# A change to a kernel

A Trainium2 kernel in raw Bass. Each change is traced through the code before it is run; then its result is given, and at the end why.

## The inputs

The reference program's inputs, by name, type and shape:

~~~text
x: float32 [8, 128, 512]
ctx_4096: float32 [8, 128, 512]
pos_BxS2: int32 [8, 128]
mask_BxSxS2_ik0: int32 [8, 128, 128]
mask_1x1xSxS2_ff0: float32 [1, 1, 128, 128]
mask_SxS2_bk0: bool [128, 128]
g_xattn: float32 [4]
g_ffn: float32 [4]
L0_xattn_Wq: float32 [512, 4096]
L0_xattn_Wk: float32 [512, 1024]
L0_xattn_Wv: float32 [512, 1024]
L0_xattn_Wo: float32 [4096, 512]
L0_ffn_base_W: float32 [512, 512]
L0_ffn_gate_W: float32 [28, 512]
L0_ffn_lora_A: float32 [28, 8, 512]
L0_ffn_lora_B: float32 [28, 512, 8]
L1_xattn_q_proj_w: float32 [4096, 512]
L1_xattn_k_proj_w: float32 [1024, 512]
L1_xattn_v_proj_w: float32 [1024, 512]
L1_xattn_o_proj_w: float32 [512, 4096]
L1_xattn_q_norm_w: float32 [128]
L1_xattn_k_norm_w: float32 [128]
L1_ffn_qweight: int32 [512, 512]
L1_ffn_scales: float32 [8192, 1]
L1_ffn_zeros: float32 [8192, 1]
L1_ffn_bias: float32 [512]
L2_xattn_w_q: float32 [512, 512]
L2_xattn_w_k: float32 [128, 512]
L2_xattn_w_v: float32 [128, 512]
L2_xattn_w_out: float32 [512, 512]
L2_ffn_gate_w: float32 [16, 512]
L2_ffn_w_gate_up: float32 [16, 256, 512]
L2_ffn_w_down: float32 [16, 512, 128]
L2_ffn_shared_w_gate_up: float32 [1024, 512]
L2_ffn_shared_w_down: float32 [512, 512]
L3_xattn_Wq: float32 [4096, 512]
L3_xattn_Wk: float32 [1024, 512]
L3_xattn_Wv: float32 [1024, 512]
L3_xattn_Wo: float32 [512, 4096]
L3_xattn_q_norm_w: float32 [128]
L3_xattn_k_norm_w: float32 [128]
L3_ffn_gate_w: float32 [8, 512]
L3_ffn_gate_b: float32 [8]
L3_ffn_expert_w: float32 [8, 512, 512]
L3_ffn_expert_b: float32 [8, 512]
~~~

## The kernel

This version passes the check below. Parts that the changes do not touch are left out, as marked.

~~~python
from collections import defaultdict
from contextlib import ExitStack
import numpy as np
import concourse.bass as bass
from concourse import mybir
F32 = mybir.dt.float32
F32R = mybir.dt.float32r
I32 = mybir.dt.int32
U8 = mybir.dt.uint8
I8 = mybir.dt.int8
ALU = mybir.AluOpType
ACT = mybir.ActivationFunctionType
AX = mybir.AxisListType.X
P = 128
NB = 8
T = NB * P
D = 512
CH = D // P
G = 8
R = 4
HG = R * P
PIECE = 1024
HALF = PIECE // 2
SLOTS = 9
RAWS = 2
EPS = 1e-5
MASKED = -1e9
FMIN = float(np.finfo(np.float32).min)
MAX_POS, THETA = 512, 10000.0
# ... lines 30 to 35 stand in the diff
LANDING = 0.4
FAR = -3.0e38
KINDS = ("rope", "norm", "plain", "norm")
class Signal:
    def __init__(self, sem, by=1):
        self.sem, self.by, self.made, self.numbers, self.counting = sem, by, 0, {}, True
    def of(self, key):
        return self.sem, self.by * (self.numbers.get(key, 0) if self.counting else self.numbers[key])
    def now(self, key):
        self.made += 1
        if self.counting:
            self.numbers[key] = self.made
        assert self.numbers[key] == self.made, key
        return self.sem, self.by
class Counting:
    def issue(self, *args, **more):
        return self
    wait_ge = then_inc = dma_start = indirect_dma_start = memset = matmul = transpose = activation = issue
    tensor_tensor = tensor_scalar = scalar_tensor_tensor = tensor_copy = tensor_reduce = reciprocal = issue
    bn_stats = bn_aggr = issue
class Schedule:
    def __init__(self, sublayers):
        self.events = defaultdict(list)
        self.steady = set()
        self.plan, self.landing, self.asked = [], [], 0
        self.items, self.slot_of, self.ready = [], {}, defaultdict(list)
        self.slot_free = [(s, None, -1) for s in range(SLOTS)]
# ... lines 63 to 69 stand in the diff
        self.events[i].append((order, len(self.events[i]), name, args, needs, frees))
    def need(self, rows, i, order, kind="float"):
        numbers = [self.asked + m for m in range(len(rows))]
        self.asked += len(rows)
        self.plan.extend((i, order, n, half, kind, row) for n, row in zip(numbers, rows)
                         for half in range(2 if kind in ("float", "quantised") else 1))
        return numbers
    def norm(self, i, stage, b, late=False):
# ... lines 78 to 80 left out
    def parts(self, i, order, name, b, count, **more):
        places = [(i, order)] + [(i + 1, later) for later in (6, 12, 22, 28, 34, 44, 48, 54, 61)]
        for part, (j, place) in enumerate(places[:count]):
# ... lines 84 to 87 left out
        units = [(g, b) for b in range(NB) for g in range(G)] if plain else [(g, b) for g in range(G) for b in range(NB)]
        self.first[layer], self.units[layer] = first, units
# ... lines 90 to 127 left out
        self.weights0 = low + out
# ... lines 129 to 135 left out
    def ffn1(self, done_at, _):
        self.weights1 = self.need(range(2), done_at[0] + 1, 67, "quantised")
        self.at(done_at[0], 1, "fill_pick")
        for b, i in enumerate(done_at):
            self.norm(i, "ffn1", b)
            self.at(i + 1, 67, "ffn1", b, needs=self.weights1,
                    frees=[(n, "ffn1", b, i + 1.7) for n in self.weights1] if b == NB - 1 else ())
        return [i + 2 for i in done_at]
    def ffn2(self, done_at, base):
# ... lines 145 to 147 left out
        first, experts = done_at[-1], SHARED_TILES + E2
        self.steps2 = [(e + j, half) for e in range(0, experts, 2) for half in range(2) for j in range(2)]
        for e in range(0, experts, 2):
            i, row = first + 2 * e, base + 3 * (e // 2)
            self.weights2.append(self.need([row], i, 74) + self.need([row + 1], i + 1, 74) + self.need([row + 2], i + 1, 75))
        for n, (e, half) in enumerate(self.steps2):
            up, down = self.weights2[e // 2][e % 2], self.weights2[e // 2][2]
            self.at(first + n, 74, "up", n, needs=[up], frees=[(up, "gate_up", (n, 1), first + n + 0.7)] if half else ())
# ... lines 156 to 180 stand in the diff
        first, row, done_at = 1, 0, [0] * NB
        for s in range(sublayers):
            layer = s // 2
            if s % 2 == 0:
                plain = KINDS[layer] == "plain"
                place = [b * G if plain else b for b in range(NB)]
                if s:
                    first = max(first + G * NB, *(done_at[b] + 1 - place[b] for b in range(NB)))
                for b in range(NB):
                    i = max(done_at[b], first + place[b] - 2) if s else first + place[b] - 1
                    self.norm(i, f"attn{layer}", b, plain and b > 1)
                done_at = self.attention(layer, first, row)
# ... lines 193 to 202 stand in the diff
            sources = 2 if kind == "quantised" else 1
            if self.raw_left < sources:
                return
            raws = [(self.raw_next + m) % RAWS for m in range(sources)]
# ... lines 207 to 219 left out
        item = self.landing[0]
# ... lines 221 to 243 left out
        end = max(self.events)
# ... lines 245 to 260 left out
def build(nc, io, out, sublayers=8):
    with ExitStack() as ctx:
        def sb(name, shape, dt=F32):
            return ctx.enter_context(nc.sbuf_tensor(name, shape, dt))
        def pb(name, width):
            return ctx.enter_context(nc.psum_tensor(name, [P, width], F32))
        signals = []
        def signal(name, by=1):
            signals.append(Signal(ctx.enter_context(nc.semaphore(name)), by))
            return signals[-1]
# ... lines 271 to 277 stand in the diff
        qT = [sb(f"qT_{k}", [P, HG], F32R) for k in "hl"]
        kT = [sb(f"kT_{k}", [P, P], F32R) for k in "hl"]
        v = [sb(f"v_{k}", [P, VSLOTS, P], F32R) for k in "hl"]
        spare = [sb(f"spare_{k}", [P, 2 * P], F32R) for k in "hl"]
        hsT = [m[0:HL // 2, :] for m in spare]
        vall = [m[:, 0:P] for m in spare]
        S = sb("S", [P, 2, HG])
        W = sb("W", [P, 2, HG])
# ... lines 286 to 293 stand in the diff
        xn = sb("xn", [P, 2, D])
        raw = sb("raw", [P, RAWS, HALF])
        routers = [sb(f"routers_{k}", [P, CH * (E2 + E3)], F32R) for k in "hl"]
        bias = sb("bias", [LO_ROW + E3 + 1, D], F32R)
        pick1 = spare[1][0:LO_ROW + E3 + 1, P:2 * P]
        choiceT = spare[0][0:LO_ROW + E3 + 1, P:2 * P]
        gates = sb("gates", [P, 8])
        comb = sb("comb", [P, NB, E2])
# ... lines 302 to 309 left out
        mv = sb("mv", [P, 2, 2])
        rstd = sb("rstd", [P, 2, 2])
        ss = sb("ss", [P, 8])
        rn = sb("rn", [P, 2, 8])
        nmx = sb("nmx", [P, 2, R])
        den = sb("den", [P, 2, R])
        rden = sb("rden", [P, 2, R])
# ... lines 317 to 323 stand in the diff
        B_sc = pb("B_sc", 512)
        B_pt = pb("B_pt", 512)
        B_oT = pb("B_oT", 512)
        B_out = pb("B_out", 512)
        qkv, qk_turned, scored, p_turned, pv, attn_out = (
# ... lines 329 to 338 stand in the diff
            signal(n) for n in ("const", "stat", "normed_x", "xnT_lo", "dequant", "v_lo", "summed", "normed", "roped_v",
                                "qT_lo", "kT_lo"))
        sc_read, masked, maxed, rden_done, pT_lo, oT_lo, x_add, mask2_made = (
            signal(n) for n in ("sc_read", "masked", "maxed", "rden", "pT_lo", "oT_lo", "x_add", "mask2"))
        route, low_read, low_gap, low_scaled, hsT_lo, pick_made, route_max, comb_made, silu, act_made, act_lo = (
# ... lines 344 to 362 stand in the diff
            return KINDS[layer], g, b, at % 2, at % VSLOTS
        def owner(layer, u):
            return (layer, u - u % G) if KINDS[layer] == "plain" else (layer, u)
        def scores_bank(kind, k):
            return (B_out, "out") if kind == "plain" and k else (B_sc, "sc")
        def halves(item):
            n, half, row = item["piece"], item["half"], item["row"]
            if item["kind"] in ("float", "quantised"):
                return [m[:, plan.slot_of[n], half * HALF:(half + 1) * HALF] for m in ring]
            if item["kind"] == "ctx":
                return [m[:, :, cols(row)] for m in ctxT]
            return [m[:, :] for m in routers]
        def landing_place(item):
# ... lines 376 to 384 stand in the diff
            read = {}
            def bank_free(*names):
                for name in names:
                    if name in read:
                        pe.wait_ge(*read[name])
            def piece(n):
                for i in plan.ready[n]:
                    pe.wait_ge(*piece_lo[plan.items[i]["engine"]].of(i))
                return tuple(m[:, plan.slot_of[n], :] for m in ring)
            def products(dst, pairs, more=()):
                steps = [s for (ah, al), (bh, bl) in pairs for s in ((ah, bh), (ah, bl), (al, bh))] + list(more)
                for n, (a, b) in enumerate(steps):
                    last = pe.matmul(dst, a, b, start=n == 0, stop=n == len(steps) - 1)
                return last
            def xn_cols(c, b):
                return tuple(m[:, c, cols(b)] for m in xnT)
            def ctx_cols(c, b):
                return tuple(m[:, c, cols(b)] for m in ctxT)
# ... lines 403 to 413 stand in the diff
                kind, g, b, k, vs = unit(layer, u)
                if kind == "plain" and g:
                    return
# ... lines 417 to 422 left out
                for i in plan.ready[plan.ctx[b]]:
                    pe.wait_ge(*piece_lo[plan.items[i]["engine"]].of(i))
# ... lines 425 to 534 left out
            def down(n):
# ... lines 536 to 539 left out
                for j in range(HB):
                    bank, name = banks2[j]
# ... lines 542 to 544 left out
            def route3(b, part):
# ... lines 546 to 548 left out
            def turn_choice(b):
                pe.wait_ge(*chosen.of(b))
                bank_free("pt")
                pe.transpose(B_pt[0:LO_ROW + E3 + 1, 0:P], choice, ident[:, :]).then_inc(*choice_turned.now(b))
                read["pt"] = choiceT_made.of(b)
            def add_bias(b):
                pe.wait_ge(*choiceT_made.of(b))
# ... lines 556 to 574 stand in the diff
        def scalar_program(act):
            v_reader, sq_reader, W_reader, qT_reader, oT_reader, pT_reader, spare_reader = {}, [], {}, [], [], [], []
            def copy(dst, src, scale=1.0):
                return act.activation(dst, src, ACT.Copy, scale=scale)
            def load_x(b):
                act.dma_start(X[:, b, :], io["x"][b]).then_inc(*x_in[b].now(0))
            def load_small(name, dst, src):
                act.dma_start(dst, src).then_inc(*small[name].now(0))
            def rows(vec):
# ... lines 584 to 711 left out
            def up(n):
                k = n % 2
                bank = (B_qkv, B_qkT)[k]
# ... lines 715 to 717 left out
                else:
                    act.wait_ge(*exped.of((2, len(plan.units[2]) - 1)))
                act.activation(S[:, k, :], bank[:, 0:512], ACT.Tanh, scale=0.5).then_inc(*tanh2.now(n))
# ... lines 721 to 724 left out
                copy(acts[k][0][:, :], S[:, k, :]).then_inc(*act_hi.now(n))
                reader[:] = [down_done.of((n, HB - 1))]
                W_reader[k] = [act_made.of(n)]
# ... lines 728 to 737 stand in the diff
        def vector_program(dve):
            S_reader = {}
            def sub(dst, a, b):
                return dve.tensor_tensor(dst, a, b, ALU.subtract)
# ... lines 742 to 744 left out
            def stepped(ins):
                ins.then_inc(*route.now(route.made))
            def prologue():
                dve.wait_ge(*small["mask0"].of(0))
# ... lines 749 to 760 left out
            def ln_stats(stage, b):
# ... lines 762 to 764 left out
                else:
                    dve.wait_ge(*x_in[b].of(0))
                if stat.made:
                    dve.wait_ge(stat.sem, stat.made)
                dve.bn_stats(st6[:, :], X[:, b, :]).then_inc(*stat.now(("part", stage, b)))
                dve.wait_ge(*stat.of(("part", stage, b)))
                if normed_x.made > 1:
                    dve.wait_ge(normed_x.sem, normed_x.made - 1)
                dve.bn_aggr(mv[:, k, :], st6[:, :]).then_inc(*stat.now((stage, b)))
            def ln_apply(stage, b):
                k = ln_place[stage, b]
# ... lines 776 to 782 stand in the diff
                sub(xnT[1][:, :, cols(b)], B_pt[:, :].rearrange("p (c t) -> p c t", c=CH), f32(xnT[0][:, :, cols(b)])
                    ).then_inc(*xnT_lo.now((stage, b)))
            def split(i):
                item = plan.items[i]
                src = landing_place(item)
                if item["kind"] == "quantised":
                    dve.wait_ge(*landed[item["raws"][0]].of(i))
                    dve.wait_ge(*landed[item["raws"][1]].of(i))
                    dve.tensor_tensor(src, src.bitcast(I32), raw[:, item["raws"][1], :], ALU.subtract
                                      ).then_inc(*dequant.now(("shift", i)))
                    dve.wait_ge(*dequant.of(("shift", i)))
                    dve.wait_ge(*scales_in.of(i))
                    dve.tensor_tensor(src, src, scales[item["half"]], ALU.mult).then_inc(*dequant.now(("scale", i)))
                if item["engine"] == "dve":
                    hi, lo = halves(item)
                    dve.wait_ge(*piece_hi.of(i))
                    sub(lo, src, f32(hi)).then_inc(*piece_lo["dve"].now(i))
            def project(layer, u):
# ... lines 801 to 899 left out
            def add_to_x(b, bank, factor, key):
                if b in x_last:
                    dve.wait_ge(*x_last[b])
                dve.scalar_tensor_tensor(out=X[:, b, :], in0=bank[:, :], scalar=factor, in1=X[:, b, :], op0=ALU.mult,
                                         op1=ALU.add).then_inc(*x_add.now(key))
                x_last[b] = x_add.of(key)
# ... lines 906 to 1044 left out
            def route3(b, part):
                if part == 0:
                    dve.wait_ge(*logits.of(("ffn3", b)))
                    dve.wait_ge(*small["gate_b"].of(0))
                    then()
                    dve.tensor_tensor(rt[:, 4, 0:E3], B_sc[:, 0:E3], gate_b[:, :], ALU.add).then_inc(*logits_read.now(b))
                    dve.wait_ge(*logits_read.of(b))
                    softmax("ffn3", b, rt[:, 1, 0:E3], rt[:, 4, 0:E3], E3)
                if part == 1:
                    first_max_a(r1[:, 3:4], rt[:, 1, 0:E3], E3)
                if part == 2:
# ... lines 1056 to 1063 stand in the diff
                    then()
                    dve.tensor_copy(choice[:, LO_ROW:LO_ROW + E3], rt[:, 2, 0:E3]).then_inc(*chosen.now(b))
            def turn_choice(b):
                dve.wait_ge(*choice_turned.of(b))
                if b:
                    dve.wait_ge(*biased.of(b - 1))
                dve.tensor_copy(choiceT, B_pt[0:LO_ROW + E3 + 1, 0:P]).then_inc(*choiceT_made.now(b))
# ... lines 1071 to 1088 stand in the diff
        def pool_program(pool):
            v_reader = {}
            def prologue():
                pool.memset(pw[:, :], -0.5).then_inc(*pw_made.now(0))
                pool.wait_ge(*small["pos"].of(0))
                for b in range(NB):
                    pool.indirect_dma_start(out=tables[:, b, :], out_offset=None, in_=io["rope"],
                                            in_offset=bass.IndirectOffsetOnAxis(ap=pos[:, b:b + 1], axis=0)
                                            ).then_inc(*rope_in[b].now(0))
                pool.wait_ge(*pw_made.of(0))
            def ln_stats(stage, b):
# ... lines 1100 to 1111 left out
            def project(layer, u):
# ... lines 1113 to 1130 left out
                else:
# ... lines 1132 to 1138 left out
                    pool.tensor_tensor(v[1][:, vs, :], f32(vall[1]), tables[:, g, :], ALU.mult
                                       ).then_inc(*v_group.now((layer, u)))
                if kind != "plain":
                    v_reader[vs] = pv.of((layer, u))
            def normalise_p(layer, u):
                k = unit(layer, u)[3]
                W3 = W[:, k, :].rearrange("p (r k) -> p r k", r=R)
# ... lines 1146 to 1153 stand in the diff
        def sync_program(sync):
            def raw_free(item, m):
                if item["before"][m] is None:
                    return
                before = plan.items[item["before"][m]]
                if before["kind"] == "quantised" and item["raws"][m] == before["raws"][1]:
                    sync.wait_ge(*dequant.of(("scale", before["id"])))
                else:
                    sync.wait_ge(*piece_lo[before["engine"]].of(before["id"]))
            def load(i):
                item = plan.items[i]
                kind, row, part = item["kind"], item["row"], cols(item["half"], HALF)
                k = item["raws"][0]
                raw_free(item, 0)
                if kind == "quantised":
# ... lines 1169 to 1174 left out
                    else:
                        sync.wait_ge(*roped_v.of((0, len(plan.units[0]) - 1)))
                    sync.dma_start(scales[item["half"]], io["scales"][row][:, part]).then_inc(*scales_in.now(i))
                elif kind == "routers":
                    sync.dma_start(raw[:, k, 0:CH * (E2 + E3)], io["routers"]).then_inc(*landed[k].now(i))
                elif kind == "ctx":
                    sync.dma_start(raw[:, k, :], io["ctxT"][row]).then_inc(*landed[k].now(i))
                else:
                    sync.dma_start(raw[:, k, :], io["pieces"][row][:, part]).then_inc(*landed[k].now(i))
            def fill_tables():
# ... lines 1185 to 1198 stand in the diff
        ln_place = {args: n % 2 for n, args in enumerate(args for name, args in plan.order if name == "ln_stats")}
        for program in (tensor_program, scalar_program, vector_program, pool_program, sync_program):
            program(Counting())
# ... lines 1202 to 1210 left out
def _chunks(w):
    return w.reshape(CH, P, -1).transpose(1, 0, 2)
def _two(w):
    return [w[:, 0:2].reshape(P, PIECE), w[:, 2:4].reshape(P, PIECE)]
# ... lines 1215 to 1231 left out
def _layout(i):
    pieces = _big(i["L0_xattn_Wq"], i["L0_xattn_Wk"], i["L0_xattn_Wv"], i["L0_xattn_Wo"])
# ... lines 1234 to 1245 left out
    gu += [w.T for w in i["L2_ffn_w_gate_up"]]
    dn = [sdn[:, k * P:(k + 1) * P].T for k in range(SHARED_TILES)] + [w.T for w in i["L2_ffn_w_down"]]
    for e in range(0, SHARED_TILES + E2, 2):
# ... lines 1249 to 1256 stand in the diff
    groups = np.arange(P) // hd
    def grouped(z):
# ... lines 1259 to 1264 stand in the diff
        "quant": np.stack(_two(_chunks(i["L1_ffn_qweight"].T))),
        "zeros": grouped(i["L1_ffn_zeros"]),
        "scales": grouped(i["L1_ffn_scales"]),
# ... lines 1268 to 1289 left out
    io = {n[3:]: nc.dram_tensor(n, a.shape, mybir.dt.from_np(a.dtype), kind="ExternalInput").ap() for n, a in arrays.items()}
# ... lines 1291 to 1295 left out
~~~

## The check

Each version is built for the chip and then run in the instruction-level simulator with its race detector on. The run must end, and the outputs must be finite and agree with the reference within bounds. A version can fail by a data race, a semaphore race, a deadlock, NaN or inf, wrong values, a read of memory that it has not written, or a refusal by the build. The simulator fills memory that was never written with NaN and refuses most reads of bytes that still belong to an earlier tile. The race detector takes semaphore waits and drains, with what follows from them, as order. Queue order serves between TensorE's matmuls and transposes, except in the row-tile case below; on another engine it does not order a compute instruction's write after an earlier compute instruction's read, whatever the distance. It also counts as data races, when nothing orders them, two engines on one PSUM bank and 32-partition quadrant, reads included; two matmuls from different row tiles of one tiling mode into one bank and quadrant; and two Pool instructions in which different Q7 cores both read or both write the same 16 partitions, the cores being counted from each operand's start partition. A wait on an engine's compute instruction covers its earlier compute instructions. Most reads of SBUF or PSUM bytes last written under another tensor's name are refused, padding included.

## Change 1, to the kernel above

~~~diff
--- before.py
+++ after.py
@@ -30,6 +30,9 @@
 E0, RANK, LORA_SCALE = 28, 8, 2.0
 E2, SHARED_TILES = 16, 4
 E3 = 8
+TILES3 = T // P + E3 - 1
+SLOT_ROWS = E3 * T + T
+CLEAR = 512
 LO_ROW = 32
 HL = E0 * RANK
 VSLOTS = 6
@@ -63,7 +66,7 @@
         self.raw_next, self.raw_left, self.raw_by = 0, RAWS, [None] * RAWS
         self.order = []
         self.first, self.units, self.five, self.tables = {}, {}, {}, {}
-        self.ctx, self.weights0, self.weights1, self.weights2, self.weights3 = {}, [], [], [], []
+        self.ctx, self.weights0, self.weights1, self.weights2 = {}, [], [], []
         self.lay_out(sublayers)
         self.run()
     def at(self, i, order, name, *args, needs=(), frees=()):
@@ -156,25 +159,26 @@
             self.at(first + n + 1, 75, "down", n, needs=[down],
                     frees=[(down, "down", (n, NB // 2 - 1), first + n + 1.7)] if half and e % 2 else ())
         return [first + len(self.steps2) - 1 + b for b in range(NB)]
-    def ffn3(self, done_at, base):
+    def ffn3(self, done_at, _):
         for b, i in enumerate(done_at):
             self.norm(i, "ffn3", b)
             self.parts(i + 1, 72, "route3", b, 4, needs=[self.routers])
+            self.at(i + 2, 62, "rank3", b)
             self.at(i + 3, 3, "turn_choice", b)
+            self.at(i + 2, 64, "slots3", b)
+            self.at(i + 3, 24, "scatter3", b)
             self.at(i + 3, 40, "add_bias", b)
         self.at(done_at[0], 1, "clear_choice")
-        first = max(done_at[b] + 2 - b for b in range(NB))
-        for e in range(0, E3, 2):
-            for j in range(2):
-                row = base + 2 * (e + j)
-                self.weights3.append(self.need([row, row + 1], first + e // 2 * NB, 74 + j))
-            for b in range(NB):
-                i = first + e // 2 * NB + b
-                for j in range(2):
-                    w = self.weights3[e + j]
-                    self.at(i, 74 + j, "expert", e + j, b, needs=w,
-                            frees=[(n, "ffn3", (e + j, b), i + 0.7) for n in w] if b == NB - 1 else ())
-        return [first + (E3 // 2 - 1) * NB + b for b in range(NB)]
+        first = done_at[-1] + 4
+        self.at(first, 0, "table3")
+        for t in range(TILES3):
+            self.at(first + 1 + max(0, t - 2), 10, "fetch3", t)
+            self.at(first + 1 + t, 15, "turn3", t)
+            self.at(first + 1 + t, 20, "split3", t)
+            self.at(first + 2 + t, 35, "tile3", t)
+        for b in range(NB):
+            self.at(first + TILES3 + 3, b, "collect3", b)
+        return [first + TILES3 + 3] * NB
     def lay_out(self, sublayers):
         self.ctx = {b: self.need([b], 1 + b, 70.5, "ctx")[0] for b in range(NB)}
         self.routers = self.need([0], 40, 0, "routers")[0]
@@ -193,10 +197,14 @@
                 row += 5 if plain else 5 * G
             else:
                 done_at = (self.ffn0, self.ffn1, self.ffn2, self.ffn3)[layer](done_at, row)
-                row += (4, 0, 3 * (SHARED_TILES + E2) // 2, 2 * E3)[layer]
+                row += (4, 0, 3 * (SHARED_TILES + E2) // 2, 0)[layer]
         self.plan.sort(key=lambda x: x[:4])
         for b in range(1, NB):
             self.at(max(0, b - 2), 1, "load_x", b)
+        if 3 in self.first:
+            for n in range(SLOT_ROWS // CLEAR):
+                self.at(self.first[1] + 8 + 2 * n, 47, "clear_slots", n)
+            self.at(self.first[3] + 8, 0, "fill_dispatch3")
     def fetch(self, now):
         while self.plan:
             _, _, n, half, kind, row = self.plan[0]
@@ -271,7 +279,6 @@
         plan = Schedule(sublayers)
         X = sb("X", [P, NB, D])
         xnT = [sb(f"xnT_{k}", [P, CH, T], F32R) for k in "hl"]
-        ctxT = [sb(f"ctxT_{k}", [P, CH, T], F32R) for k in "hl"]
         ring = [sb(f"ring_{k}", [P, SLOTS, PIECE], F32R) for k in "hl"]
         qk = sb("qk", [P, (R + 1) * P])
         sq = sb("sq", [P, (R + 1) * P])
@@ -286,8 +293,6 @@
         pT = [sb(f"pT_{k}", [P, HG], F32R) for k in "hl"]
         oT = [sb(f"oT_{k}", [P, HG], F32R) for k in "hl"]
         tables = sb("tables", [P, NB, P])
-        mask0 = [sb("mask0_keep", [P, NB, P], I8), sb("mask0_minus", [P, NB, P], I8)]
-        mask2 = mask0[0][:, :, :].rearrange("p b k -> p (b k)").bitcast(F32)[:, 0:P]
         mask13 = sb("mask13", [P, P])
         mask2u = sb("mask2u", [P, P], U8)
         ident = sb("ident", [P, P])
@@ -317,7 +322,40 @@
         rt = sb("rt", [P, 8, E0])
         r1 = sb("r1", [P, 16])
         hs = sb("hs", [P, 2, HL])
+        with ExitStack() as until_last_layer:
+            def early(name, shape, dt):
+                return until_last_layer.enter_context(nc.sbuf_tensor(name, shape, dt))
+            ctxT = [early(f"ctxT_{k}", [P, CH, T], F32R) for k in "hl"]
+            mask0 = [early("mask0_keep", [P, NB, P], I8), early("mask0_minus", [P, NB, P], I8)]
+            mask2 = mask0[0][:, :, :].rearrange("p b k -> p (b k)").bitcast(F32)[:, 0:P]
+        raw3 = sb("raw3", [P, 3, CH * D])
+        y3 = sb("y3", [P, 4, D])
+        before3, ones3 = sb("before3", [P, P], F32R), sb("ones3", [P, P], F32R)
+        onehot3, count3 = sb("onehot3", [P, NB, E3], F32R), sb("count3", [P, NB + 1, E3], F32R)
         choice = hs[:, 0, 0:LO_ROW + E3 + 1]
+        def f32(ap):
+            return ap.bitcast(F32)
+        def cols(n, width=P):
+            return slice(n * width, (n + 1) * width)
+        dispatch = tables[:, :, :].rearrange("p a n -> p (a n)")
+        def places(start, *shape, dt=F32):
+            size = int(np.prod(shape))
+            ap = dispatch[:, start:start + size].bitcast(dt) if dt != F32 else dispatch[:, start:start + size]
+            return ap.rearrange("p (a n) -> p a n", a=shape[0]) if len(shape) == 2 else ap
+        DISPATCH3 = 2 * P + 80 + 2 * TILES3 + 1
+        both3 = places(0, 2 * P)
+        region3, steps3, upto3 = places(256, E3), places(264, NB), places(272, E3, E3)
+        tile_rows3, lane3, tile_no3 = places(336, TILES3), places(351, 1), places(352, TILES3)
+        slot3, slot3_i = places(528, NB), places(536, NB, dt=I32)
+        y_row3, y_row3_i = places(544, NB), places(552, NB, dt=I32)
+        tiles3, end3, coef3, shift3 = places(560, E3), places(568, E3), places(576, E3), places(584, E3)
+        expert3, row3 = places(592, TILES3), places(608, TILES3)
+        weight3_i, row3_i = places(624, TILES3, dt=I32), places(640, TILES3, dt=I32)
+        work3, past3 = places(656, TILES3, E3), places(784, TILES3, E3 - 1)
+        rows3 = [m[:, k, :] for m in (S, W) for k in range(2)]
+        collected3 = [raw3[:, b // CH, cols(b % CH, D)] for b in range(NB)]
+        slots_x = nc.dram_tensor("slots_x", (SLOT_ROWS, D), F32).ap()
+        slots_y = nc.dram_tensor("slots_y", (TILES3 * P, D), F32).ap()
         scales = [tables[:, :, :].rearrange("p a n -> p (a n)")[:, h * HALF:(h + 1) * HALF] for h in range(2)]
         B_qkv = pb("B_qkv", 1024)
         B_qkT = pb("B_qkT", 1024)
@@ -329,10 +367,13 @@
             signal(n) for n in ("qkv", "qk_turned", "scored", "p_turned", "pv", "attn_out"))
         ln_turned, low_done, low_turned, ffn0_done, ffn1_done, logits, gate_up, down_done = (
             signal(n) for n in ("ln_turned", "low", "low_turned", "ffn0", "ffn1", "logits", "gate_up", "down"))
-        choice_turned, biased, ffn3_done = (signal(n) for n in ("choice_turned", "biased", "ffn3"))
+        choice_turned, biased, ranked, counted, rows_turned, tile_done = (
+            signal(n) for n in ("choice_turned", "biased", "ranked", "counted", "rows_turned", "tile_done"))
         tanhed, xnT_hi, piece_hi, v_hi, qk_copied, squared, qT_hi, kT_hi, exped, pT_hi, oT_hi = (
             signal(n) for n in ("tanhed", "xnT_hi", "piece_hi", "v_hi", "qk_copied", "squared", "qT_hi", "kT_hi", "exped",
                                 "pT_hi", "oT_hi"))
+        rows_hi, weight_hi = signal("rows_hi"), signal("weight_hi")
+        y_copied = {"act": signal("y_copied_act"), "dve": signal("y_copied_dve")}
         low_copied, gap_exp, route_exp, hsT_hi, tanh2, act_hi = (
             signal(n) for n in ("low_copied", "gap_exp", "route_exp", "hsT_hi", "tanh2", "act_hi"))
         const, stat, normed_x, xnT_lo, dequant, v_lo, summed, normed, roped_v, qT_lo, kT_lo = (
@@ -344,19 +385,23 @@
             signal(n) for n in ("route", "low_read", "low_gap", "low_scaled", "hsT_lo", "pick", "route_max", "comb", "silu",
                                 "act", "act_lo"))
         logits_read, chosen, choiceT_made = (signal(n) for n in ("logits_read", "chosen", "choiceT"))
+        onehot_made, slot_made, tabled, rows_lo = (signal(n) for n in ("onehot", "slot", "tabled", "rows_lo"))
+        weight_lo = {"dve": signal("weight_lo_dve"), "pool": signal("weight_lo_pool")}
         variance, rstd_done, mean_square, rms, roped, v_group, probs, pw_made = (
             signal(n) for n in ("variance", "rstd", "mean_square", "rms", "roped", "v_group", "probs", "pw"))
         piece_lo = {"dve": signal("piece_lo_dve"), "pool": signal("piece_lo_pool")}
         rope_in = [signal(f"rope{b}", 16) for b in range(NB)]
         landed = [signal(f"landed{k}", 16) for k in range(RAWS)]
+        cleared, dispatch_in = signal("cleared", 16), signal("dispatch_in", 16)
+        y_stored = [signal(f"y_stored{k}", 16) for k in range(4)]
+        scattered = [signal(f"scattered{b}", 16) for b in range(4)]
+        rows_in = [signal(f"rows_in{k}", 16) for k in range(4)]
+        weight_in = [signal(f"weight_in{k}", 16) for k in range(3)]
+        y_in = [signal(f"y_in{b}", 16) for b in range(NB)]
         scales_in, cols_in, stored = signal("scales_in", 16), signal("cols_in", 16), signal("stored", 16)
         x_in = [signal(f"x_in{b}", 16) for b in range(NB)]
         small = {n: signal(f"{n}_in", 16) for n in ("ident", "g_xattn", "g_ffn", "pos", "mask0", "mask13", "mask2", "norm_w0",
                                                     "norm_w1", "norm_w2", "norm_w3", "groupmask", "gate_b", "rev", "bias")}
-        def f32(ap):
-            return ap.bitcast(F32)
-        def cols(n, width=P):
-            return slice(n * width, (n + 1) * width)
         def unit(layer, u):
             g, b = plan.units[layer][u]
             at = plan.first[layer] + u
@@ -376,9 +421,17 @@
             src = raw[:, item["raws"][0], 0:CH * (E2 + E3) if item["kind"] == "routers" else HALF]
             return src.rearrange("p (c t) -> p c t", c=CH) if item["kind"] == "ctx" else src
         freed_by = {"qkv": qkv, "attn_out": attn_out, "low": low_done, "ffn0": ffn0_done, "ffn1": ffn1_done,
-                    "gate_up": gate_up, "down": down_done, "ffn3": ffn3_done}
+                    "gate_up": gate_up, "down": down_done}
         banks2 = [(B_out, "out"), (B_sc, "sc"), (B_pt, "pt"), (B_oT, "oT")]
-        banks3 = [(B_out, "out"), (B_oT, "oT"), (B_qkv[:, 0:D], "qkv"), (B_qkv[:, D:2 * D], "qkv second")]
+        def normed_rows(stage, b):
+            if stage == "ffn3" and b % 4 > 1:
+                return raw[:, b % 2, :]
+            return xn[:, ln_place[stage, b], :]
+        turn_banks3, banks3 = [(B_pt, "pt"), (B_sc, "sc")], [(B_out, "out"), (B_oT, "oT")]
+        def y_by(t):
+            return ("act", "dve")[t % 2]
+        def weight3(t):
+            return [m[:, 2 * (t % 4):2 * (t % 4) + 2, :].rearrange("p s n -> p (s n)") for m in ring]
         acts = [pT, oT]
         HB, HH = NB // 2, HL // 2
         def tensor_program(pe):
@@ -403,11 +456,10 @@
             def two(w0, w1, c, width=D):
                 return tuple(m[:, cols(c % 2, width)] for m in (w0, w1)[c // 2])
             def ln_turn(stage, b):
-                k = ln_place[stage, b]
                 pe.wait_ge(*normed_x.of((stage, b)))
                 bank_free("pt")
                 for c in range(CH):
-                    t = pe.transpose(B_pt[:, cols(c)], xn[:, k, cols(c)], ident[:, :])
+                    t = pe.transpose(B_pt[:, cols(c)], normed_rows(stage, b)[:, cols(c)], ident[:, :])
                 t.then_inc(*ln_turned.now((stage, b)))
                 read["pt"] = xnT_lo.of((stage, b))
             def project(layer, u):
@@ -556,19 +608,41 @@
                 bank_free("oT")
                 pe.matmul(B_oT[:, :], choiceT, bias[:, :], start=True, stop=True).then_inc(*biased.now(b))
                 read["oT"] = x_add.of(("bias3", b))
-            def expert(e, b):
-                w0, w1 = (piece(n) for n in plan.weights3[e])
-                if e == 0 and b == 0 and "qkv" in read:
-                    read["qkv second"] = read["qkv"]
-                bank, name = banks3[(2 * b + e % 2) % 4]
+            def rank3(b):
+                pe.wait_ge(*onehot_made.of(b))
+                bank_free("sc")
+                pe.matmul(B_sc[:, 0:E3], before3[:, :], onehot3[:, b, :], start=True, stop=False)
+                pe.matmul(B_sc[:, 0:E3], ones3[:, :], count3[:, b, :], start=False, stop=True).then_inc(*ranked.now(b))
+                read["sc"] = slot_made.of(("read", b))
+            def table3():
+                pe.wait_ge(*onehot_made.of(("count", NB - 1)))
+                bank_free("oT")
+                pe.matmul(B_oT[:, 0:E3], ones3[:, :], count3[:, NB, :], start=True, stop=True).then_inc(*counted.now(0))
+                read["oT"] = tabled.of("steps")
+            def turn3(t):
+                bank, name = turn_banks3[t % 2]
+                pe.wait_ge(*rows_in[t % 4].of(t))
                 bank_free(name)
-                products(bank[:, :], [(xn_cols(c, b), two(w0, w1, c)) for c in range(CH)]).then_inc(*ffn3_done.now((e, b)))
-                read[name] = x_add.of(("ffn3", e, b))
+                for c in range(CH):
+                    n = pe.transpose(bank[:, cols(c)], rows3[t % 4][:, cols(c)], ident[:, :])
+                n.then_inc(*rows_turned.now(t))
+                read[name] = rows_lo.of(t)
+            def tile3(t):
+                bank, name = banks3[t % 2]
+                pe.wait_ge(*rows_lo.of(t))
+                for by in ("pool", "dve"):
+                    pe.wait_ge(*weight_lo[by].of(t))
+                bank_free(name)
+                w = weight3(t)
+                products(bank[:, :], [(xn_cols(c, t % NB), tuple(m[:, cols(c, D)] for m in w)) for c in range(CH)]
+                         ).then_inc(*tile_done.now(t))
+                read[name] = y_copied[y_by(t)].of(t)
             pe.wait_ge(*small["ident"].of(0))
             parts = {"ln_turn": ln_turn, "project": project, "turn_q": turn_q, "split_k": split_k, "scores": scores,
                      "turn_p": turn_p, "times_v": times_v, "attn_out": output, "low": low, "turn_low": turn_low,
                      "ffn0": ffn0, "ffn1": ffn1, "route2": route2, "up": up, "down": down, "route3": route3,
-                     "turn_choice": turn_choice, "add_bias": add_bias, "expert": expert}
+                     "turn_choice": turn_choice, "add_bias": add_bias, "rank3": rank3, "table3": table3, "turn3": turn3,
+                     "tile3": tile3}
             for name, args in plan.order:
                 if name in parts:
                     parts[name](*args)
@@ -728,10 +802,30 @@
             def route3(b, part):
                 if part == 0:
                     softmax("ffn3", b, E3, rt[:, 4, 0:E3])
+            def turn3(t):
+                act.wait_ge(*rows_turned.of(t))
+                if t >= NB:
+                    act.wait_ge(*tile_done.of(t - NB))
+                copy(xnT[0][:, :, cols(t % NB)], turn_banks3[t % 2][0][:, :].rearrange("p (c t) -> p c t", c=CH)
+                     ).then_inc(*rows_hi.now(t))
+            def split3(t):
+                act.wait_ge(*weight_in[t % 3].of(t))
+                if t > 3:
+                    act.wait_ge(*tile_done.of(t - 4))
+                for half in range(2):
+                    part = cols(half, 2 * D)
+                    copy(weight3(t)[0][:, part], raw3[:, t % 3, part]).then_inc(*weight_hi.now((t, half)))
+            def tile3(t):
+                if y_by(t) == "act":
+                    act.wait_ge(*tile_done.of(t))
+                    if t > 3:
+                        act.wait_ge(*y_stored[t % 4].of(t - 4))
+                    copy(y3[:, t % 4, :], banks3[t % 2][0][:, :]).then_inc(*y_copied["act"].now(t))
             prologue()
             parts = {"load_x": load_x, "ln_turn": ln_turn, "split": split, "project": project, "turn_q": turn_q,
                      "split_k": split_k, "scores": scores, "exp": exp, "turn_p": turn_p, "times_v": times_v, "low": low,
-                     "turn_low": turn_low, "route2": route2, "up": up, "route3": route3}
+                     "turn_low": turn_low, "route2": route2, "up": up, "route3": route3, "turn3": turn3, "split3": split3,
+                     "tile3": tile3}
             for name, args in plan.order:
                 if name in parts:
                     parts[name](*args)
@@ -776,7 +870,12 @@
                 dve.wait_ge(*rstd_done.of((stage, b)))
                 if ln_turned.numbers and normed_x.made > 1:
                     dve.wait_ge(ln_turned.sem, normed_x.made - 1)
-                dve.tensor_scalar(xn[:, k, :], X[:, b, :], mv[:, k, 0:1], rstd[:, k, 1:2], ALU.subtract, ALU.mult
+                if stage == "ffn3" and b > 3:
+                    dve.wait_ge(*scattered[b % 4].of(b - 4))
+                elif stage == "ffn3" and b > 1:
+                    last = [item for item in plan.items if b % 2 in item["raws"]][-1]
+                    dve.wait_ge(*piece_lo[last["engine"]].of(last["id"]))
+                dve.tensor_scalar(normed_rows(stage, b), X[:, b, :], mv[:, k, 0:1], rstd[:, k, 1:2], ALU.subtract, ALU.mult
                                   ).then_inc(*normed_x.now((stage, b)))
             def ln_turn(stage, b):
                 dve.wait_ge(*xnT_hi.of((stage, b)))
@@ -1056,8 +1155,15 @@
                     first_max_b(rt[:, 2, 0:E3], E3)
                 if part == 3:
                     then()
-                    dve.tensor_scalar(comb[:, b, 0:E3], rt[:, 2, 0:E3], gates[:, 7:8], None, ALU.mult
-                                      ).then_inc(*comb_made.now(("ffn3", b)))
+                    if b == 0:
+                        dve.wait_ge(*dispatch_in.of(0))
+                        dve.tensor_copy(before3[:, :], both3[:, 0:P])
+                        dve.tensor_copy(ones3[:, :], both3[:, P:2 * P])
+                        dve.tensor_scalar(count3[:, 0, :], region3, 0.0, None, ALU.mult).then_inc(*onehot_made.now("zero"))
+                    dve.tensor_copy(onehot3[:, b, :], rt[:, 2, 0:E3]).then_inc(*onehot_made.now(b))
+                    dve.wait_ge(*onehot_made.of(b))
+                    dve.tensor_tensor(count3[:, b + 1, :], f32(count3[:, b, :]), f32(onehot3[:, b, :]), ALU.add
+                                      ).then_inc(*onehot_made.now(("count", b)))
                     if b:
                         dve.wait_ge(*choice_turned.of(b - 1))
                     stepped(dve.tensor_copy(choice[:, 0:E3], rt[:, 2, 0:E3]))
@@ -1071,18 +1177,86 @@
             def add_bias(b):
                 dve.wait_ge(*biased.of(b))
                 add_to_x(b, B_oT, gates[:, 7:8], ("bias3", b))
-            def expert(e, b):
-                dve.wait_ge(*ffn3_done.of((e, b)))
-                if e == 0:
-                    dve.wait_ge(*comb_made.of(("ffn3", b)))
-                add_to_x(b, banks3[(2 * b + e % 2) % 4][0], comb[:, b, e:e + 1], ("ffn3", e, b))
+            def slots3(b):
+                dve.wait_ge(*ranked.of(b))
+                if b:
+                    dve.wait_ge(*slot_made.of(("sum", b - 1)))
+                dve.tensor_tensor(work3[:, 0, :], B_sc[:, 0:E3], region3, ALU.add).then_inc(*slot_made.now(("read", b)))
+                dve.wait_ge(*slot_made.of(("read", b)))
+                dve.tensor_tensor(work3[:, 1, :], work3[:, 0, :], f32(onehot3[:, b, :]), ALU.mult
+                                  ).then_inc(*slot_made.now(("pick", b)))
+                dve.wait_ge(*slot_made.of(("pick", b)))
+                dve.tensor_reduce(slot3[:, b:b + 1], work3[:, 1, :], AX, ALU.add).then_inc(*slot_made.now(("sum", b)))
+                dve.wait_ge(*slot_made.of(("sum", b)))
+                dve.tensor_copy(slot3_i[:, b:b + 1], slot3[:, b:b + 1]).then_inc(*slot_made.now(b))
+            def table3():
+                def per_tile(ap, n):
+                    return ap.unsqueeze(1).to_broadcast([P, TILES3, n])
+                counts = work3[:, 0:E3, :]
+                dve.wait_ge(*counted.of(0))
+                dve.tensor_tensor(counts, B_oT[:, 0:E3].unsqueeze(2).to_broadcast([P, E3, NB]),
+                                  steps3.unsqueeze(1).to_broadcast([P, E3, NB]), ALU.is_gt).then_inc(*tabled.now("steps"))
+                dve.wait_ge(*tabled.of("steps"))
+                dve.tensor_reduce(tiles3, counts, AX, ALU.add).then_inc(*tabled.now("tiles"))
+                dve.wait_ge(*tabled.of("tiles"))
+                dve.tensor_tensor(counts, upto3, tiles3.unsqueeze(1).to_broadcast([P, E3, E3]), ALU.mult
+                                  ).then_inc(*tabled.now("upto"))
+                dve.tensor_scalar(coef3, tiles3, -float(P), float(T), ALU.mult, ALU.add).then_inc(*tabled.now("coef"))
+                dve.wait_ge(*tabled.of("upto"))
+                dve.tensor_reduce(end3, counts, AX, ALU.add).then_inc(*tabled.now("end"))
+                dve.wait_ge(*tabled.of("end"))
+                dve.tensor_tensor(past3, per_tile(end3[:, 0:E3 - 1], E3 - 1),
+                                  tile_no3.unsqueeze(2).to_broadcast([P, TILES3, E3 - 1]), ALU.is_le
+                                  ).then_inc(*tabled.now("past"))
+                dve.wait_ge(*tabled.of("past"))
+                dve.tensor_tensor(work3[:, :, 0:E3 - 1], past3, per_tile(coef3[:, 0:E3 - 1], E3 - 1), ALU.mult
+                                  ).then_inc(*tabled.now("jumps"))
+                dve.tensor_reduce(expert3, past3, AX, ALU.add).then_inc(*tabled.now("expert"))
+                dve.wait_ge(*tabled.of("jumps"))
+                dve.tensor_reduce(row3, work3[:, :, 0:E3 - 1], AX, ALU.add).then_inc(*tabled.now("jump"))
+                dve.wait_ge(*tabled.of("expert"))
+                dve.tensor_scalar(weight3_i, expert3, float(P), lane3, ALU.mult, ALU.add).then_inc(*tabled.now("weights"))
+                dve.wait_ge(*tabled.of("jump"))
+                dve.tensor_tensor(row3_i, row3, tile_rows3, ALU.add).then_inc(*tabled.now("rows"))
+                dve.tensor_tensor(shift3, end3, tiles3, ALU.subtract).then_inc(*tabled.now("start"))
+                dve.wait_ge(*tabled.of("start"))
+                dve.scalar_tensor_tensor(out=shift3, in0=shift3, scalar=float(P), in1=region3, op0=ALU.mult,
+                                         op1=ALU.subtract).then_inc(*tabled.now("shift"))
+                dve.wait_ge(*tabled.of("shift"))
+                dve.tensor_tensor(work3[:, 0:NB, :], f32(onehot3[:, :, :]), shift3.unsqueeze(1).to_broadcast([P, NB, E3]), ALU.mult
+                                  ).then_inc(*tabled.now("shifts"))
+                dve.wait_ge(*tabled.of("shifts"))
+                dve.tensor_reduce(y_row3, work3[:, 0:NB, :], AX, ALU.add).then_inc(*tabled.now("y"))
+                dve.wait_ge(*tabled.of("y"))
+                dve.tensor_tensor(y_row3_i, y_row3, slot3, ALU.add).then_inc(*tabled.now("y_rows"))
+            def turn3(t):
+                dve.wait_ge(*rows_hi.of(t))
+                sub(xnT[1][:, :, cols(t % NB)], turn_banks3[t % 2][0][:, :].rearrange("p (c t) -> p c t", c=CH),
+                    f32(xnT[0][:, :, cols(t % NB)])).then_inc(*rows_lo.now(t))
+            def split3(t):
+                hi, lo = weight3(t)
+                for half, width in ((0, 2 * D), (1, D)):
+                    part = slice(half * 2 * D, half * 2 * D + width)
+                    dve.wait_ge(*weight_hi.of((t, half)))
+                    ins = sub(lo[:, part], raw3[:, t % 3, part], f32(hi[:, part]))
+                ins.then_inc(*weight_lo["dve"].now(t))
+            def tile3(t):
+                if y_by(t) == "dve":
+                    dve.wait_ge(*tile_done.of(t))
+                    if t > 3:
+                        dve.wait_ge(*y_stored[t % 4].of(t - 4))
+                    dve.tensor_copy(y3[:, t % 4, :], banks3[t % 2][0][:, :]).then_inc(*y_copied["dve"].now(t))
+            def collect3(b):
+                dve.wait_ge(*y_in[b].of(0))
+                add_to_x(b, collected3[b], gates[:, 7:8], ("ffn3", b))
             prologue()
             parts = {"ln_stats": ln_stats, "ln_apply": ln_apply, "ln_turn": ln_turn, "split": split, "project": project,
                      "normalise": normalise, "fill_tables": fill_tables, "turn_q": turn_q, "split_k": split_k, "mask": mask,
                      "probs": denominators, "turn_p": turn_p, "times_v": times_v, "attn_out": output, "low": low,
                      "turn_low": turn_low, "ffn0": ffn0, "fill_pick": fill_pick, "ffn1": ffn1, "route2": route2, "up": up,
                      "down": down, "clear_choice": clear_choice, "route3": route3, "turn_choice": turn_choice,
-                     "add_bias": add_bias, "expert": expert}
+                     "add_bias": add_bias, "slots3": slots3, "table3": table3, "turn3": turn3, "split3": split3,
+                     "tile3": tile3, "collect3": collect3}
             for name, args in plan.order:
                 if name in parts:
                     parts[name](*args)
@@ -1146,8 +1320,49 @@
                 pool.wait_ge(*rden_done.of((layer, u)))
                 pool.tensor_tensor(W3, W3, rden[:, k, :].unsqueeze(2).to_broadcast([P, R, P]), ALU.mult
                                    ).then_inc(*probs.now((layer, u)))
+            def scatter3(b):
+                pool.wait_ge(*slot_made.of(b))
+                pool.wait_ge(*normed_x.of(("ffn3", b)))
+                if b == 0:
+                    pool.wait_ge(*cleared.of(SLOT_ROWS // CLEAR - 1))
+                pool.indirect_dma_start(out=slots_x, out_offset=bass.IndirectOffsetOnAxis(ap=slot3_i[:, b:b + 1], axis=0),
+                                        in_=normed_rows("ffn3", b), in_offset=None).then_inc(*scattered[b % 4].now(b))
+            def fetch3(t):
+                if t == 0:
+                    pool.wait_ge(*tabled.of("rows"))
+                    for b in range(NB - 4, NB):
+                        pool.wait_ge(*scattered[b % 4].of(b))
+                    pool.wait_ge(*p_turned.of((3, len(plan.units[3]) - 1)))
+                    pool.wait_ge(*qkv.of((3, len(plan.units[3]) - 1)))
+                if t > 3:
+                    pool.wait_ge(*rows_turned.of(t - 4))
+                pool.indirect_dma_start(out=rows3[t % 4], out_offset=None, in_=slots_x,
+                                        in_offset=bass.IndirectOffsetOnAxis(ap=row3_i[:, t:t + 1], axis=0)
+                                        ).then_inc(*rows_in[t % 4].now(t))
+                if t > 2:
+                    pool.wait_ge(*weight_lo["dve"].of(t - 3))
+                    pool.wait_ge(*weight_lo["pool"].of(t - 3))
+                pool.indirect_dma_start(out=raw3[:, t % 3, :], out_offset=None, in_=io["experts"],
+                                        in_offset=bass.IndirectOffsetOnAxis(ap=weight3_i[:, t:t + 1], axis=0)
+                                        ).then_inc(*weight_in[t % 3].now(t))
+            def split3(t):
+                hi, lo = weight3(t)
+                pool.wait_ge(*weight_hi.of((t, 1)))
+                pool.tensor_tensor(lo[:, cols(3, D)], raw3[:, t % 3, cols(3, D)], f32(hi[:, cols(3, D)]), ALU.subtract
+                                   ).then_inc(*weight_lo["pool"].now(t))
+            def collect3(b):
+                if b == 0:
+                    for t in range(TILES3 - 4, TILES3):
+                        pool.wait_ge(*y_stored[t % 4].of(t))
+                    pool.wait_ge(*tabled.of("y_rows"))
+                    pool.wait_ge(*weight_lo["dve"].of(TILES3 - 1))
+                    pool.wait_ge(*weight_lo["pool"].of(TILES3 - 1))
+                pool.indirect_dma_start(out=collected3[b], out_offset=None, in_=slots_y,
+                                        in_offset=bass.IndirectOffsetOnAxis(ap=y_row3_i[:, b:b + 1], axis=0)
+                                        ).then_inc(*y_in[b].now(0))
             prologue()
-            parts = {"ln_stats": ln_stats, "split": split, "project": project, "probs": normalise_p}
+            parts = {"ln_stats": ln_stats, "split": split, "project": project, "probs": normalise_p, "scatter3": scatter3,
+                     "fetch3": fetch3, "split3": split3, "collect3": collect3}
             for name, args in plan.order:
                 if name in parts:
                     parts[name](*args)
@@ -1185,14 +1400,23 @@
                 last = max(i["id"] for i in plan.items if i["kind"] == "quantised")
                 sync.wait_ge(*dequant.of(("scale", last)))
                 sync.dma_start(tables[:, :, :], io["groupcols"].partition_broadcast(P)).then_inc(*cols_in.now(0))
-            parts = {"load": load, "fill_tables": fill_tables}
+            def clear_slots(n):
+                sync.dma_start(slots_x[n * CLEAR:(n + 1) * CLEAR, :], io["zero"]).then_inc(*cleared.now(n))
+            def fill_dispatch3():
+                sync.wait_ge(*v_group.of((2, len(plan.units[2]) - 1)))
+                sync.dma_start(dispatch[:, 0:DISPATCH3], io["dispatch3"]).then_inc(*dispatch_in.now(0))
+            def tile3(t):
+                sync.wait_ge(*y_copied[y_by(t)].of(t))
+                sync.dma_start(slots_y[t * P:(t + 1) * P, :], y3[:, t % 4, :]).then_inc(*y_stored[t % 4].now(t))
+            parts = {"load": load, "fill_tables": fill_tables, "clear_slots": clear_slots, "fill_dispatch3": fill_dispatch3,
+                     "tile3": tile3}
             for name, args in plan.order:
                 if name in parts:
                     parts[name](*args)
             for b in range(NB):
                 sync.wait_ge(*x_last[b])
                 sync.dma_start(out[b], X[:, b, :]).then_inc(*stored.now(b))
-            for done in (stored, *landed, scales_in, cols_in, *x_in, *small.values(), *rope_in):
+            for done in (stored, *landed, scales_in, cols_in, cleared, dispatch_in, *y_stored, *scattered, *rows_in, *weight_in, *y_in, *x_in, *small.values(), *rope_in):
                 if done.made:
                     sync.wait_ge(done.sem, done.by * done.made)
         x_last = {}
@@ -1249,8 +1473,13 @@
         pieces += [_chunks(gu[e]).reshape(P, PIECE), _chunks(gu[e + 1]).reshape(P, PIECE),
                    np.concatenate([dn[e], dn[e + 1]], axis=1)]
     pieces += _big(*(i[f"L3_xattn_W{k}"].T for k in "qkvo"))
-    for w in i["L3_ffn_expert_w"]:
-        pieces += _two(_chunks(w.T))
+    def along(row):
+        return np.broadcast_to(np.asarray(row, np.float32).reshape(1, -1), (P, np.size(row)))
+    tiles, lane = np.arange(TILES3), np.arange(P)[:, None]
+    dispatch3 = np.concatenate([
+        np.triu(np.ones((P, P), np.float32), 1), np.ones((P, P), np.float32), along(T * np.arange(E3)),
+        along(P * np.arange(NB)), along(np.tril(np.ones((E3, E3)))), (P * tiles + lane).astype(np.float32),
+        lane.astype(np.float32), along(tiles)], axis=1)
     freq = (1.0 / THETA ** (np.arange(0, P, 2, dtype=np.float32) / np.float32(P))).astype(np.float32)
     angle = np.arange(MAX_POS, dtype=np.float32)[:, None] * freq[None, :]
     cos, sin = np.cos(angle), np.sin(angle)
@@ -1259,6 +1488,9 @@
         return np.stack(_two(_chunks(np.repeat(z.reshape(D, D // 32).T, 32, axis=0))))
     return {
         "pieces": np.stack(pieces),
+        "experts": np.stack([_chunks(w.T).reshape(P, CH * D) for w in i["L3_ffn_expert_w"]]).reshape(E3 * P, CH * D),
+        "dispatch3": dispatch3,
+        "zero": np.zeros((CLEAR, D), np.float32),
         "ctxT": i["ctx_4096"].reshape(NB, P, CH, P).transpose(0, 3, 2, 1).reshape(NB, P, HALF),
         "routers": np.concatenate([_chunks(i["L2_ffn_gate_w"].T).reshape(P, -1),
                                    _chunks(i["L3_ffn_gate_w"].T).reshape(P, -1)], axis=1),
~~~

### Trace

1. Diff in order.
- Constants: `TILES3` = 8+8-1 = 15, `SLOT_ROWS` = 9216, `CLEAR` = 512.
- Schedule: the dense `expert` events go; rank3, slots3, scatter3, table3, fetch3, turn3, split3, tile3, collect3, clear_slots and fill_dispatch3 come.
- SBUF: ctxT and mask0 move into an inner ExitStack; raw3, y3, before3, ones3, onehot3, count3 take the freed bytes. `places` carves `tables`; `rows3` reuses S and W; two DRAM tensors are added.
- Signals: ffn3_done goes, about 38 net come.
- PE: normed_rows in ln_turn, rank3 on B_sc, table3 on B_oT, turn3 on B_pt/B_sc, tile3 on B_out/B_oT.
- ACT, DVE, Pool, SP: matching parts. ln_apply gets scatter and raw waits. Inputs: experts, dispatch3, zero.

2. Space. ctxT is 2·4·1024·4 = 32768 bytes, mask0 2048. raw3 is 3·2048·4 = 24576 and y3 8192, exactly 32768. before3 and ones3 take 1024, onehot3 256, count3 288: 1568 of 2048. The total does not grow. Visible signals number near 180 with the additions, under the 256 on the core, of which some are reserved.

3. Are aliased bytes written under the new name before a read, and after the old readers? raw3: the first gather follows `pool.wait_ge(*qkv.of((3, ...)))`, and the last ctxT reader is PE's projection. The gather fills each row whole. y3: copies follow tile_done, later on PE than qkv. before3 overlays mask0_keep, also mask2; DVE writes it in route3 part 3 for b=0, after block 0's attention in layer 3, whose waits through exp and PE come after the layer 2 masks. The mask lines are left out, so this rests on that chain.

4. `tables` layout. dispatch3 columns: 128+128, region at 256, steps 264, upto 272 to 336, tile rows 336 to 351, lane 351, tile numbers 352 to 367. `DISPATCH3` = 256+80+30+1 = 367. Scratch: slot3 528, work3 656 to 776, past3 784 to 889; no overlap. SP fills after v_group of layer 2's last unit, which covers Pool's earlier reads; DVE waits `dispatch_in.of(0)` before its first touch.

5. Rank arithmetic. before3 is triu with k=1, so out[m] counts earlier lanes of the expert; ones3 with count3[:, b] adds earlier blocks. `count3[:, 0, :]` is region3·0. The before3 and ones3 copies have no increment, but PE waits `onehot_made.of(b)`, a later DVE instruction, which covers them. All matmul operands are F32R, written as F32R by DVE, with values at most 8. The pair opens with start=True and closes with stop=True.

6. B_sc and B_oT. rank3 calls bank_free("sc") and leaves slot_made read; slots3's first instruction is its only PSUM reader. route3's own PE lines are left out. table3 frees "oT" after bias3 and leaves tabled "steps", the only reader of B_oT there. turn3 on sc at t=1 and tile3 on oT at t=1 use the same dictionary. In turn3, ACT reads, then DVE reads after rows_hi, then PE waits rows_lo: no two engines on one bank. The PSUM page's bank rule is met.

7. table3 hazards on DVE. steps → wait → tiles → wait → upto rewrites counts after its read. end waits upto; past waits end, which also covers coef. jumps rewrites work3 after end. jump waits jumps; "shifts" rewrites work3 after jump was waited. shift3 in place waits start. Every reread value has a wait; the Vector page says that the DRAIN does not make a same-engine read-after-write safe.

8. Values. tiles = ceil(count/128), summing to at most 15. For tile t in expert e, row = 128t + Σ(1024 − 128·tiles). With every token on expert 7, tile 14 reads from 7168+1792 = 8960 to 9087, inside 9216. Unused tiles read cleared zeros. y row = slot + 128·start − 1024e = 128·start + rank. Weight row = 128e + lane matches `experts`.

9. Scatter sources. b=0,1,4,5 use xn, b=2,3,6,7 use raw[b%2]. ln_apply(4) waits `scattered[0].of(0)`; that scatter stands at i(4)−1, order 24, earlier in the schedule, so no cycle. ln_apply(2) waits piece_lo of the last item in raw 0; with the expert weights gone that item belongs to layer 3's attention, split before its use. PE's older reads are covered by the ln_turned wait.

10. Can scatters collide in DRAM? Destinations are unique by rank, within and across blocks. Pool waits the full `cleared` count, 18·16 = 288, so shared increments do no harm. Scatters b and b+1 are unordered yet touch different rows; only a detector that took the whole of slots_x per scatter would object. fetch3(0) waits all four scattered semaphores at b=4..7, each cumulative.

11. Tile pipeline. t=0,1,2 fetch at first+1; t=3 at first+2 waits weight_lo(0), split at first+1. t=7: rows slot 3 after rows_turned(3), raw3 slot 1 after weight_lo(4), ring slots 6 and 7 after tile_done(3). t=14: xnT columns 6 after tile_done(6), y3 slot 2 after y_stored of 10. For t<4 the old ring readers, Wo included, precede `counted`, hence `tabled.of("rows")`. The lo columns are 0 to 1536 on DVE and 1536 to 2048 on Pool, complete and disjoint; Pool touches no PSUM.

12. Are S and W free at fetch3(0)? It waits p_turned of the last unit; scores, exp and probs precede that. Later readers of S are not printed.

13. Collection. y_stored at t=11..14 covers residues 3,0,1,2, so all of slots_y has landed. raw3 slots 0 and 1 are overwritten after both weight_lo of tile 14. DVE waits y_in[b] and x_last. The factor `gates[:, 7:8]` is no longer per block; add_bias(b) at i+3, 40 already follows route3 of b+1 at i+3, 22, so it reads as a constant column.

14. Removed waits. comb_made ("ffn3", b) guarded only the expert part; the onehot copy reading rt[:, 2] is now waited at once. The "qkv second" bank goes with its user. The final SP wait lists all the new DMA signals.

15. Weighing. No certain fault is found. The riskiest new access is the gather into raw3 over ctxT, closed by Pool's wait on `qkv.of((3, len(plan.units[3]) - 1))`. The residual risk is the unordered scatters into slots_x and unprinted readers of S or tables, both pointing to a race. The forecast is a pass.

Verdict before the run: it passes the check (chance of passing: 72 in 100).

### Result

The version passed the check. It also gave the right result on a Trainium2 chip.

## Why change 1 passed

A near version failed with a semaphore race:

~~~text
SemaphoreRace: Activation (I-28540) waits for semaphore $202 y_stored >= 16, which can be met by SP (I-40831) (incremented it to 16) and also by SP (I-40837) (incremented it to 64): on hardware the wait may pass after either.
~~~

From that version to this one (the hunks that bear on the fault; 2 others are left out):

~~~diff
--- before.py
+++ after.py
@@ -393,5 +393,6 @@
         rope_in = [signal(f"rope{b}", 16) for b in range(NB)]
         landed = [signal(f"landed{k}", 16) for k in range(RAWS)]
-        cleared, dispatch_in, y_stored = signal("cleared", 16), signal("dispatch_in", 16), signal("y_stored", 16)
+        cleared, dispatch_in = signal("cleared", 16), signal("dispatch_in", 16)
+        y_stored = [signal(f"y_stored{k}", 16) for k in range(4)]
         scattered = [signal(f"scattered{b}", 16) for b in range(4)]
         rows_in = [signal(f"rows_in{k}", 16) for k in range(4)]
@@ -819,5 +820,5 @@
                     act.wait_ge(*tile_done.of(t))
                     if t > 3:
-                        act.wait_ge(*y_stored.of(t - 4))
+                        act.wait_ge(*y_stored[t % 4].of(t - 4))
                     copy(y3[:, t % 4, :], banks3[t % 2][0][:, :]).then_inc(*y_copied["act"].now(t))
             prologue()
@@ -1244,5 +1245,5 @@
                     dve.wait_ge(*tile_done.of(t))
                     if t > 3:
-                        dve.wait_ge(*y_stored.of(t - 4))
+                        dve.wait_ge(*y_stored[t % 4].of(t - 4))
                     dve.tensor_copy(y3[:, t % 4, :], banks3[t % 2][0][:, :]).then_inc(*y_copied["dve"].now(t))
             def collect3(b):
@@ -1406,5 +1408,5 @@
             def tile3(t):
                 sync.wait_ge(*y_copied[y_by(t)].of(t))
-                sync.dma_start(slots_y[t * P:(t + 1) * P, :], y3[:, t % 4, :]).then_inc(*y_stored.now(t))
+                sync.dma_start(slots_y[t * P:(t + 1) * P, :], y3[:, t % 4, :]).then_inc(*y_stored[t % 4].now(t))
             parts = {"load": load, "fill_tables": fill_tables, "clear_slots": clear_slots, "fill_dispatch3": fill_dispatch3,
                      "tile3": tile3}
~~~

The easiest place to break is the reuse of `y3[:, t % 4, :]`. Up to four stores run at once, and the copy for tile t may overwrite its slot only after the store of tile t - 4 has landed.

The near version counted every store on one `y_stored`. For t = 4, ACT waited `y_stored.of(0)`, that is 16. The message says SP's I-40831 (likely store 0) meets this, and so does I-40837, which raised it to 64 (likely store 3). Nothing on the way to tile 4's copy waited for any of those stores. The DMA page gives the rule: a DMA's 16 increments come from engines that finish independently, so with two in flight on one semaphore a count of 16 may mix their parts. The copy could then overwrite slot 0 while store 0 still reads it.

Here `y_stored = [signal(f"y_stored{k}", 16) for k in range(4)]` gives each slot its own semaphore. Store t waits `y_copied[y_by(t)].of(t)`, and that copy waited `y_stored[t % 4].of(t - 4)`. So each semaphore has one store in flight, and a wait for 16·n has one meaning. `rows_in`, `weight_in` and `scattered` are chained the same way. `cleared` is shared by 18 DMAs, but is waited for only at its full 288.

The trace in hindsight. The forecast was right, yet no step asked whether two stores in flight could meet one `y_stored` wait. Step 11 named the slot wait ("y3 slot 2 after y_stored of 10") and step 13 the last four stores; neither noted that each semaphore has one store in flight. Step 10 did consider shared increments, for `cleared` only.

Step 2 is false in "Visible signals number near 180": the printed declarations give 151.

Steps 3 and 12 rested on left-out lines, about mask readers and readers of S and W; step 13's constant gate column was inferred. The pass settles for the checker the doubts in step 15 about unordered scatters and unprinted readers; the chip run gave the right result.

To carry over. When a change adds a ring of DMA stores whose slots are reused, check for every partial-count wait that each DMA on the same semaphore that it does not count is ordered after the wait or after the increments that it counts. One semaphore per slot, with each new DMA issued only after the slot's previous one was waited for, satisfies this.
